# A change to a kernel

A Trainium2 kernel in raw Bass. Each change is traced through the code before it is run; then its result is given, and at the end why.

## The inputs

From the reference program:

~~~python
kernel_name = 'mk_metaformer_d1_conv_nchw128_r4_4e395d'
_drawn_inputs = setup_inputs
def setup_inputs(seed: int=0):
    np.random.seed(seed)
    _w = jnp.asarray
    def _rec_inputs():
        import jax
        import jax.numpy as jnp
        _gk = jax.random.key(seed)
        x = -7.109e-05 + 0.9999 * jax.random.normal(jax.random.fold_in(_gk, 1), (8, 32, 64, 64), jnp.float32)
        return x
    x = _rec_inputs()
    def _L0_conv_setup():
        import jax, jax.numpy as jnp
        import numpy as np
        HEADS = 4
        WS = 8
        EPS = 1e-06
        key = jax.random.key(seed)
        k1, k2, k3 = jax.random.split(key, 3)
        B, C, H, W = (8, 32, 64, 64)
        x = jax.random.normal(k1, (B, C, H, W), dtype=jnp.float32)
        norm_w = jnp.ones((C,), dtype=jnp.float32)
        norm_b = jnp.zeros((C,), dtype=jnp.float32)
        qkv_w = jax.random.normal(k2, (3 * C, C), dtype=jnp.float32) * C ** (-0.5)
        qkv_b = jnp.zeros((3 * C,), dtype=jnp.float32)
        proj_w = jax.random.normal(k3, (C, C), dtype=jnp.float32) * C ** (-0.5)
        proj_b = jnp.zeros((C,), dtype=jnp.float32)
        return {'x': x, 'norm_w': norm_w, 'norm_b': norm_b, 'qkv_w': qkv_w, 'qkv_b': qkv_b, 'proj_w': proj_w, 'proj_b': proj_b}
    _L0_conv_all = _L0_conv_setup()
    _L0_conv_in = {k: v for k, v in _L0_conv_all.items() if k in ('norm_w', 'norm_b', 'qkv_w', 'qkv_b', 'proj_w', 'proj_b')}
    del _L0_conv_all
    def _L0_ffn_setup():
        import jax, jax.numpy as jnp
        import numpy as np
        B, N, D, C, E, K = (8, 2048, 32, 32, 8, 2)
        key = jax.random.key(seed)
        k0, k1, k2 = jax.random.split(key, 3)
        x = jax.random.normal(k0, (B, N, D), dtype=jnp.float32)
        router_w = jax.random.normal(k1, (D, E), dtype=jnp.float32) * 0.05
        router_b = jnp.zeros((E,), dtype=jnp.float32)
        expert_w = jax.random.normal(k2, (E, D, C), dtype=jnp.float32) * (1.0 / np.sqrt(D))
        expert_b = jnp.zeros((E, C), dtype=jnp.float32)
        return {'x': x, 'router_w': router_w, 'router_b': router_b, 'expert_w': expert_w, 'expert_b': expert_b}
    _L0_ffn_all = _L0_ffn_setup()
    _L0_ffn_in = {k: v for k, v in _L0_ffn_all.items() if k in ('router_w', 'router_b', 'expert_w', 'expert_b')}
    del _L0_ffn_all
    return {'x': x, 'L0_conv_norm_w': _L0_conv_in['norm_w'], 'L0_conv_norm_b': _L0_conv_in['norm_b'], 'L0_conv_qkv_w': _L0_conv_in['qkv_w'], 'L0_conv_qkv_b': _L0_conv_in['qkv_b'], 'L0_conv_proj_w': _L0_conv_in['proj_w'], 'L0_conv_proj_b': _L0_conv_in['proj_b'], 'L0_ffn_router_w': _L0_ffn_in['router_w'], 'L0_ffn_router_b': _L0_ffn_in['router_b'], 'L0_ffn_expert_w': _L0_ffn_in['expert_w'], 'L0_ffn_expert_b': _L0_ffn_in['expert_b']}
def setup_inputs(seed=0):
    import zlib
    import numpy as np
    out = dict(_drawn_inputs(seed))
    spreads = {'L0_conv_norm_w': (1.0, 0.2),
     'L0_conv_norm_b': (0.0, 0.1),
     'L0_conv_qkv_b': (0.0, 0.1),
     'L0_conv_proj_b': (0.0, 0.1),
     'L0_ffn_router_b': (0.0, 0.1),
     'L0_ffn_expert_b': (0.0, 0.1)}
    factors = {}
    for name, (base, spread) in spreads.items():
        noise = np.random.default_rng([zlib.crc32(name.encode()), seed]).standard_normal(out[name].shape)
        drawn = base * np.exp(spread * noise) if base else spread * noise
        out[name] = jnp.asarray(drawn.astype(out[name].dtype))
    for name, factor in factors.items():
        out[name] = (out[name] * factor).astype(out[name].dtype)
    return out
~~~

## The kernel

This version passes the check below. Parts that the changes do not touch are left out, as marked.

~~~python
from contextlib import ExitStack
import concourse.bass as bass
from concourse import mybir
B, C, H, W = 8, 32, 64, 64
HEADS, WS, E = 4, 8, 8
D = C // HEADS
TOK = WS * WS
NW = W // WS
P = 128
IMG = P // C
GROUPS = B // IMG
CHUNK = WS * W
BANDS = H // WS
CHUNKS = GROUPS * BANDS
QUAD = 4
QUADS = CHUNKS // QUAD
PAIRS = IMG // 2
HALVES = HEADS // 2
# ... lines 19 to 29 stand in the diff
ALU = mybir.AluOpType
ACT = mybir.ActivationFunctionType
AX = mybir.AxisListType
def metaformer_block(nc, io):
    x_v = io["x"].rearrange("(g b) c y x -> g (b c) (y x)", b=IMG)
    out_v = io["out"].rearrange("(g b) c (n y) x -> (b c) g n (y x)", b=IMG, y=WS)
    with ExitStack() as ctx:
        def sb(name, shape, dt=F32):
            return ctx.enter_context(nc.sbuf_tensor(name, shape, dt))
        def sem(name):
            return ctx.enter_context(nc.semaphore(name))
        stage = sb("stage", [P, CHUNKS * CHUNK])
# ... lines 42 to 48 stand in the diff
        window_work = sb("window_work", [P, 4 * CHUNK])
        shifted = window_work[:, :].rearrange("p (s n) -> p s n", s=4)
        shifted_unit = window_work[:, :].rearrange("p (u s g k) -> p u (s g) k", u=2, s=2, k=TOK)
        out_sb = sb("out_sb", [P, 2, CHUNK])
        v_cols = sb("v_cols", [P, 2, NW * IMG * HALVES, 2, 2, D])
        v_flat = v_cols[:].rearrange("p u g b n d -> p (u g b n d)")
# ... lines 55 to 63 stand in the diff
        inst_s = sb("inst_s", [P, CHUNKS])
        inst_t = sb("inst_t", [P, CHUNKS])
        x_cur = sb("x_cur", [P, CHUNK])
# ... lines 67 to 73 stand in the diff
        o_norm = sb("o_norm", [P, 2, 8, 32])
        o_chan = sb("o_chan", [P, CHUNK])
        gate_parts = sb("gate_parts", [P, SPLITS, CHUNK], BF16)
        gate_rows = sb("gate_rows", [P, QUADS * QUAD * CHUNK], BF16)
        logit, logit_t, g_a, g_b, g_mask1, g_mask2, g_rest, gate_t = (
            v_flat[:, k * CHUNK:(k + 1) * CHUNK] for k in range(8))
        small = sb("small", [P, 9, CHUNK // E])
        weights = sb("weights_sb", [P, io["weights"].shape[1]])
        const, at = {}, 0
        for n, dims in WEIGHTS:
            cols = dims[0] * (dims[1] if len(dims) > 1 else 1)
            const[n] = weights[:, at:at + cols]
            if len(dims) > 1:
                const[n] = const[n].rearrange("p (a n) -> p a n", a=dims[0])
# ... lines 88 to 97 stand in the diff
        score_banks = psum[:, 2:6, :]
        x_loaded = [sem(f"x_loaded{q}") for q in range(QUADS)]
        x_start_loaded = sem("x_start_loaded")
        first_loaded = sem("first_loaded")
        weights_loaded = sem("weights_loaded")
        gate_in_loaded = sem("gate_in_loaded")
        filled = sem("filled")
        x_win_ready = sem("x_win_ready")
        def norm_sems(tag):
            return {n: sem(f"{tag}_{n}") for n in
                    ("centred_ps", "squared", "var_ps", "std_ready", "rstd_ready", "rstd_ps", "normed")}
        ln1, ln2 = norm_sems("ln1"), norm_sems("ln2")
        stats_done = sem("stats_done")
        inst_step = sem("inst_step")
        inst_std = sem("inst_std")
# ... lines 113 to 118 stand in the diff
        v_ps = sem("v_ps")
        q_done = sem("q_done")
# ... lines 121 to 123 left out
        score_ps = sem("score_ps")
# ... lines 125 to 136 left out
        gate_step = sem("gate_step")
        gate_exp = sem("gate_exp")
        gates_in = [sem(f"gates_in{j}") for j in range(QUAD)]
        x_rep_in = [sem(f"x_rep_in{u}") for u in range(2)]
        x_rep_pool = sem("x_rep_pool")
# ... lines 142 to 145 left out
        y_step = sem("y_step")
        summed = sem("summed")
# ... lines 148 to 158 stand in the diff
            per = BANDS // QUAD
            start = 2 * CHUNK
            sp.dma_start(stage[:, 0:start], x_v[0, :, 0:start]).then_inc(x_start_loaded, 16)
            for q in range(QUADS):
                skip = start if q == 0 else 0
                sp.dma_start(stage[:, q * QUAD * CHUNK + skip:(q + 1) * QUAD * CHUNK],
                             x_v[q // per, :, (q % per) * QUAD * CHUNK + skip:(q % per + 1) * QUAD * CHUNK]
                             ).then_inc(x_loaded[q], 16)
            def move_gates(ats):
                for j, at in enumerate(ats):
                    for s in range(SPLITS):
                        sp.dma_start(gate_rows[32 * s:32 * s + 32, bass.ds(at, CHUNK)],
                                     gate_parts[32 * j:32 * j + 32, s, :]).then_inc(gates_in[j], 16)
# ... lines 172 to 184 stand in the diff
                used0, used1 = sp.snap(q * (2 * QUAD) + (4 + Y)), sp.snap(q * (2 * QUAD) + (8 + Y))
                split = sp.snap(q * GATE_OPS + (2 * GATE_OPS + ONE))
                ats = [sp.snap(q * (QUAD * CHUNK) + (QUAD + j) * CHUNK) for j in range(QUAD)]
                sp.wait_ge(y_step, used0)
                repeat_tokens(ats[0], 0)
                sp.wait_ge(gate_step, split)
                move_gates(ats)
                sp.wait_ge(y_step, used1)
                repeat_tokens(ats[2], 1)
        @block.gpsimd
        def _(pool):
            pool.sem_inc(out_free, OUT)
            pool.sem_inc(pool_scaled, PS)
            pool.memset(v_flat, 0.0).then_inc(filled, 1)
            pool.wait_ge(filled, 1)
            for b in range(2):
                pool.memset(v_cols[b * 64:b * 64 + 64, :, :, b, 1, :].rearrange("p u g d -> p (u g) d"),
                            1.0).then_inc(filled, 1)
                pool.wait_ge(filled, 2 + b)
            pool.wait_ge(x_start_loaded, 16)
            for q in range(QUADS):
                pool.wait_ge(x_loaded[q], 16)
                with pool.Fori(q * QUAD, (q + 1) * QUAD) as c:
                    pool.tensor_copy(
                        x_win[:, bass.ds(c * CHUNK, CHUNK)].rearrange("p (win y x) -> p win y x", win=NW, y=WS),
# ... lines 210 to 215 stand in the diff
                    pool.wait_ge(x_rep_in[j // 2], quad * REPEATS[j // 2] + REPEATS[j // 2])
                pool.wait_ge(gate_copied, c * 2 + (i + 1))
                pool.wait_ge(y_step, c * 2 + (i + 1))
                pool.tensor_tensor(scaled[i * IMG], x_rep[:, j // 2, 0, j % 2, :], gate_copy[i][:, :],
                                   ALU.mult).then_inc(pool_scaled, 1)
            def store(quad, half, j):
                c = quad * (2 * QUAD) + (half * QUAD + j)
                pool.wait_ge(summed, c + (1 + SUM))
                pool.dma_start(out_v[:, bass.ds(quad, 1), half * QUAD + j, :].rearrange("p a n -> p (a n)"),
                               out_sb[:, j % 2, :]).then_inc(stored, 16)
            def left(quad, half, j):
                pool.wait_ge(stored, quad * (2 * QUAD * 16) + (half * QUAD + j + 1) * 16)
                pool.sem_inc(out_free, 1)
            def repeat_tokens(quad, b):
# ... lines 230 to 237 stand in the diff
                        scale(i * 2 + u, j, 0)
                        if j >= 1:
# ... lines 240 to 249 left out
        def cols(half):
            return slice(0, CHUNK) if half is None else slice(half * CHUNK // 2, (half + 1) * CHUNK // 2)
        def centre(pe, sems, quad, j, source, half=None, banks=(0, 1)):
            c = quad * QUAD + j
            if half != 1:
                pe.wait_ge(sems["squared"], c + (1 + XC - len(banks)))
            one = nc.tensor.matmul(bank[banks[j % len(banks)]][:, cols(half)], const["c_centre"][:, :], source(c, half),
# ... lines 257 to 279 stand in the diff
            act.wait_ge(sems["centred_ps"], c + 1)
            nc.scalar.activation(target[:, bass.ds(c * CHUNK, CHUNK)], centred[:, :], ACT.Copy)
            if j == 0:
                act.wait_ge(sems["var_ps"], quad + ONE)
            nc.scalar.activation(squares[:, j, :], centred[:, :], ACT.Square).then_inc(sems["squared"], 1)
# ... lines 285 to 291 stand in the diff
            nc.vector.reciprocal(rstd[:, :], std[:, :]).then_inc(sems["rstd_ready"], 1)
        def normalise(dve, sems, quad, j, target, banks):
            c = quad * QUAD + j
            at = bass.ds(c * CHUNK, CHUNK)
# ... lines 296 to 302 stand in the diff
        def _(pe):
            for s, k in ((proj_ps, ONE), (ln1["var_ps"], ONE), (ln2["var_ps"], ONE),
                         (ln1["rstd_ps"], ONE), (ln2["rstd_ps"], ONE)):
                pe.sem_inc(s, k)
            pe.sem_inc(y_step, Y)
            pe.sem_inc(turned_ps, TURNED)
# ... lines 309 to 316 stand in the diff
                        pe.wait_ge(x_start_loaded, 16)
                    if j == (2 if q == 0 else 0):
# ... lines 319 to 332 stand in the diff
                pe.wait_ge(x_cur_ready, m + 1)
                pe.wait_ge(x2_done, m + 1)
                nc.tensor.matmul(bank[0][:, :], const["c_wq"][:, :], x_cur[:, :],
                                 start=True, stop=True).then_inc(q_ps, 1)
            def keys(m):
                pe.wait_ge(q_done, m + 1)
                nc.tensor.matmul(bank[0][:, :], const["c_wk"][:, :], x_cur[:, :],
                                 start=True, stop=True).then_inc(k_ps, 1)
            def values(m):
                pe.wait_ge(k_done, m + 1)
                for w in range(NW):
                    for hl in range(2):
                        last = nc.tensor.matmul(bank[SHARED][64 * hl:64 * hl + 64, w * 64:w * 64 + 64],
                                                x_cur[:, w * TOK:w * TOK + TOK], const["c_wv"][:, hl, :],
                                                start=True, stop=True)
                last.then_inc(v_ps, 1)
            def scores(m, u, hf):
# ... lines 350 to 353 left out
                for pp in range(2):
                    for par in range(2):
                        win = hf * 4 + pp * 2 + par
                        for b in range(IMG):
                            rows = slice(C * b, C * b + C)
                            last = nc.tensor.matmul(score_banks[64 * par:64 * par + 64, b, pp * 256:pp * 256 + 256],
                                                    q_two[rows, u, win * TOK:win * TOK + TOK],
                                                    k_head[rows, u, :, win * TOK:win * TOK + TOK], start=True, stop=True)
                last.then_inc(score_ps, 1)
            def turn(n, v):
# ... lines 364 to 367 left out
                for half_b in range(2):
                    for hh in range(HALVES):
                        k = half_b * HALVES + hh
                        at = pp * 256 + hh * P
                        last = nc.tensor.transpose(bank[TURN_BANKS[v % 2]][:, k * P:k * P + P],
                                                   shifted[:, unit % 2 * 2 + half_b, at:at + P], const["c_ident"][:, :])
                last.then_inc(turned_ps, 1)
            def weigh(n, u, v):
# ... lines 376 to 381 left out
                for par in range(2):
                    for hh in range(HALVES):
                        for half_b in range(2):
                            b, win = ip * 2 + half_b, hf * 4 + pp * 2 + par
                            at, k = hh * 256 + (win % 4) * TOK, half_b * HALVES + hh
                            last = nc.tensor.matmul(
# ... lines 388 to 391 left out
                last.then_inc(pv_ps, 1)
# ... lines 393 to 399 left out
            def chunk(m, u, first=False, final=False):
                before = (m - 1, 1 - u)
                for hf in range(2):
# ... lines 403 to 415 left out
                    elif hf == 0:
                        pe.wait_ge(x2_done, CHUNKS - 2 + X2)
                        pe.wait_ge(v_done, CHUNKS * 2)
# ... lines 419 to 434 left out
                    if hf == 1 and not first:
                        if final:
                            pe.wait_ge(ln2["std_ready"], 1 + ONE)
# ... lines 438 to 440 left out
                    turn(m, 4 * hf + 1)
                    if behind:
# ... lines 443 to 456 stand in the diff
                chunk(i * 2 + 2, 0)
            chunk(CHUNKS - 1, 1, final=True)
            turn(CHUNKS - 1, NW - 2)
# ... lines 460 to 480 stand in the diff
                at = c * CHUNK
                if deep and not (enter and k < 2):
# ... lines 483 to 486 left out
                elif k in (2, 6):
                    pe.wait_ge(gate_copied, c * 2 + (k // IMG + 1))
                else:
                    pe.wait_ge(scaled_done, c * DVE_UNITS + {0: 1, 1: 2, 3: 3, 4: 4, 5: 5, 7: 6}[k])
# ... lines 491 to 518 stand in the diff
                    pe.wait_ge(gates_in[j], quad * (SPLITS * 16) + SPLITS * 16)
                    for k in range(2 * IMG):
# ... lines 521 to 547 stand in the diff
        @block.scalar
        def _(act):
            for sems in (ln1, ln2):
                act.sem_inc(sems["squared"], XC)
                act.sem_inc(sems["std_ready"], ONE)
            act.sem_inc(exp_done, EXP)
            act.dma_start(weights[:, 0:first_cols], io["weights"][:, 0:first_cols]).then_inc(first_loaded, 16)
            act.dma_start(weights[:, first_cols:], io["weights"][:, first_cols:]).then_inc(weights_loaded, 16)
            act.dma_start(gate_in, io["gate_sel"]).then_inc(gate_in_loaded, 16)
# ... lines 557 to 570 left out
            def current(m):
                nc.scalar.activation(x_cur[:, :], act_all[:, bass.ds(m * CHUNK, CHUNK)], ACT.Identity,
                                     bias=inst_t[:, bass.ds(m, 1)], scale=inst_s[:, bass.ds(m, 1)]
# ... lines 574 to 578 left out
            def copy_keys(m):
                act.wait_ge(k_ps, m + 1)
                act.wait_ge(k_masks, m)
                nc.scalar.activation(k_sb[:, :], bank[0][:, :], ACT.Identity,
                                     bias=const["c_kb"][:, 0:1]).then_inc(k_done, 1)
            def mask_keys(m, u, h):
                if h == 0:
                    act.wait_ge(k_done, m + 1)
                one = nc.scalar.activation(k_head[:, u, h, :], k_sb[:, :], ACT.Copy,
                                           scale=const["c_masks"][:, IMG + h:IMG + h + 1])
                if h == HEADS - 1:
                    one.then_inc(k_masks, 1)
            def copy_values(m, u):
                act.wait_ge(v_ps, m + 1)
                for hl in range(2):
                    nc.scalar.activation(v_cols[64 * hl:64 * hl + 64, u, :, hl, 0, :],
                                         bank[SHARED][64 * hl:64 * hl + 64, :].rearrange("p (g d) -> p g d", d=D),
                                         ACT.Copy).then_inc(v_done, 1)
            def exps(n, w):
                act.wait_ge(turned_ps, n * NW + (w + 1 + TURNED))
                nc.scalar.activation(probs[:, w % 4, :], bank[TURN_BANKS[w % 2]][:, :], ACT.Exp).then_inc(exp_done, 1)
# ... lines 600 to 636 left out
            act.wait_ge(x_win_ready, CHUNKS)
# ... lines 638 to 641 left out
            act.wait_ge(filled, 3)
# ... lines 643 to 651 left out
            def layer_norm(quad):
                for j in range(QUAD):
                    square(act, ln2, quad, j, t_norm)
                deviations(act, ln2, quad, const["c_eps"][:, 1:2])
            def gate_exps(quad):
                act.wait_ge(gate_step, quad * GATE_OPS + (10 + ONE))
                nc.scalar.activation(small[:, 5, :], small[:, 4, :], ACT.Exp).then_inc(gate_exp, 1)
            def gate_logits(quad):
                act.wait_ge(logits_ps, quad + 1)
# ... lines 661 to 676 stand in the diff
                c = quad * QUAD + j
                act.wait_ge(gate_ps, c * 8 + (i * IMG + 1))
                act.wait_ge(pool_scaled, c * 2 + (i + 1))
                nc.scalar.activation(gate_copy[i][:, :], bank[4][:, :], ACT.Copy).then_inc(gate_copied, 1)
            def mixture(quad, gate_next=False, norm_next=False):
                if gate_next:
                    gate_logits(quad + 1)
                for j in range(QUAD):
                    for i in range(2):
                        copy_gates(quad, j, i)
                        if norm_next and j == 0:
                            square(act, ln2, quad + 2, 2 * i, t_norm)
                            square(act, ln2, quad + 2, 2 * i + 1, t_norm)
                        if norm_next and (j, i) == (1, 0):
                            deviations(act, ln2, quad + 2, const["c_eps"][:, 1:2])
# ... lines 692 to 703 stand in the diff
            mixture(QUADS - 2, gate_next=True)
            mixture(QUADS - 1)
        @block.vector
        def _(dve):
            for s, k in ((ln1["normed"], NORMED), (ln2["normed"], NORMED), (x2_done, X2),
                         (scaled_done, SC), (summed, SUM), (gate_step, ONE),
                         (ln1["rstd_ready"], ONE), (ln2["rstd_ready"], ONE)):
                dve.sem_inc(s, k)
            def statistics(c):
                dve.wait_ge(ln1["normed"], c + (1 + NORMED))
                nc.vector.bn_stats(stats[:, bass.ds(c, 1), :].rearrange("p a s -> p (a s)"),
                                   act_all[:, bass.ds(c * CHUNK, CHUNK)]).then_inc(stats_done, 1)
# ... lines 716 to 719 left out
            def instance_affine(g):
                dve.wait_ge(inst_std, g + 1)
                nc.vector.reciprocal(inst[:, 1, g:g + 1], inst[:, 0, g:g + 1]).then_inc(inst_step, 1)
# ... lines 723 to 729 left out
                at = slice(g * BANDS, (g + 1) * BANDS)
                nc.vector.tensor_copy(inst_s[:, at], inst[:, 2, g:g + 1].to_broadcast([P, BANDS]))
                nc.vector.tensor_scalar(inst_t[:, at], inst[:, 3, g:g + 1].to_broadcast([P, BANDS]),
                                        -1.0, const["c_nb"][:, 0:1], ALU.mult, ALU.add).then_inc(affine_ready, 1)
            def first_norm(quad):
                for j in range(QUAD):
# ... lines 736 to 742 stand in the diff
                reciprocals_first(q + 1)
                first_norm(q)
                for j in range(QUAD):
                    statistics(q * QUAD + j)
            dve.wait_ge(weights_loaded, 16)
            nc.vector.tensor_scalar(qb_scaled[:, :], const["c_qb"][:, :], SCALE, None, ALU.mult)
# ... lines 749 to 751 left out
            first_norm(QUADS - 2)
            for j in range(QUAD):
                statistics((QUADS - 2) * QUAD + j)
            for j in range(QUAD):
                normalise(dve, ln1, QUADS - 1, j, act_all, LN1_BANKS)
                if j >= 1:
                    statistics((QUADS - 1) * QUAD + j - 1)
# ... lines 759 to 764 stand in the diff
            nc.vector.tensor_copy(gate_sel[:, :], gate_in)
            def shift(m, hf, ip):
                unit = hf * 2 + ip
                dve.wait_ge(score_ps, m * 2 + (hf + 1))
# ... lines 769 to 772 left out
                nc.vector.tensor_tensor(shifted_unit[:, unit % 2, :, :], t,
                                        neg_max[:, unit, :].unsqueeze(2).to_broadcast([P, 2 * PAIRS * HEADS, TOK]),
                                        ALU.add).then_inc(shifted_done, 1)
            def divide(n, hf):
                dve.wait_ge(pv_ps, n * NW + (4 * hf + 4))
                t = o_tok[:, hf, :, :]
                nc.vector.transpose(t.rearrange("p g c -> p (g c)"), bank[OUT_BANK][:, :]).then_inc(o_turned, 1)
# ... lines 780 to 783 left out
                for p in range(PAIRS):
                    last = nc.vector.tensor_tensor(
# ... lines 786 to 789 left out
                last.then_inc(o_normed, 1)
            def turn_back(n, hf):
                dve.wait_ge(o_normed, n * 2 + (hf + 1))
                dve.wait_ge(proj_ps, n + ONE)
                nc.vector.transpose(o_chan[:, hf * 256:hf * 256 + 256],
                                    o_norm[:, hf, :, :].rearrange("p g c -> p (g c)")).then_inc(o_back, 1)
            def residual(n, bank_at=0):
                dve.wait_ge(proj_ps, n + 1 + ONE)
                at = bass.ds(n * CHUNK, CHUNK)
                nc.vector.scalar_tensor_tensor(out=act_all[:, at], in0=bank[bank_at][:, :], scalar=proj_bias[:, 0:1],
                                               in1=x_win[:, at], op0=ALU.add, op1=ALU.add).then_inc(x2_done, 1)
# ... lines 801 to 832 left out
            def gates(quad, n):
                dve.wait_ge(gate_step, quad * GATE_OPS + (n + ONE))
                if n == 1:
                    one = v.transpose(logit_t, logit)
                elif n == 2:
                    one = v.tensor_reduce(small[:, best, :], g(logit_t), AX.X, ALU.max)
                elif n == 3:
                    one = v.tensor_tensor(g(g_a), g(logit_t), wide(best), ALU.is_equal)
                elif n == 4:
                    one = v.tensor_tensor(g(g_b), g(g_a), rank8, ALU.mult)
                elif n == 5:
                    one = v.tensor_reduce(small[:, best_rank, :], g(g_b), AX.X, ALU.max)
                elif n == 6:
                    one = v.tensor_tensor(g(g_mask1), g(g_b), wide(best_rank), ALU.is_equal)
                elif n == 7:
                    one = v.scalar_tensor_tensor(out=g_rest, in0=g_mask1, scalar=FAR, in1=logit_t,
                                                 op0=ALU.mult, op1=ALU.add)
                elif n == 8:
                    one = v.tensor_reduce(small[:, second, :], g(g_rest), AX.X, ALU.max)
                elif n == 9:
                    one = v.tensor_tensor(small[:, gap, :], small[:, second, :], small[:, best, :], ALU.subtract)
                elif n == 10:
                    one = v.tensor_tensor(g(g_a), g(g_rest), wide(second), ALU.is_equal)
                elif n == 11:
                    one = v.tensor_tensor(g(g_b), g(g_a), rank8, ALU.mult)
                elif n == 12:
                    one = v.tensor_reduce(small[:, second_rank, :], g(g_b), AX.X, ALU.max)
                elif n == 13:
                    one = v.tensor_tensor(g(g_mask2), g(g_b), wide(second_rank), ALU.is_equal)
                elif n == 14:
                    dve.wait_ge(gate_exp, quad + 1)
                    one = v.tensor_scalar(small[:, total, :], small[:, e_gap, :], 1.0, None, ALU.add)
                elif n == 15:
                    one = v.reciprocal(small[:, p_best, :], small[:, total, :])
                elif n == 16:
                    one = v.tensor_tensor(small[:, p_second, :], small[:, e_gap, :], small[:, p_best, :], ALU.mult)
                elif n == 17:
                    one = v.tensor_tensor(g(g_a), g(g_mask1), wide(p_best), ALU.mult)
                elif n == 18:
                    one = v.tensor_tensor(g(g_b), g(g_mask2), wide(p_second), ALU.mult)
                elif n == 19:
# ... lines 874 to 880 stand in the diff
                one.then_inc(gate_step, 1)
            def combine(quad, j):
# ... lines 883 to 885 left out
                nc.vector.tensor_tensor(
# ... lines 887 to 889 left out
                    ALU.add).then_inc(summed, 1)
            def mixture(quad, gate_next=False, norm_next=False):
                for j in range(QUAD):
                    c = quad * QUAD + j
                    if j % 2 == 0:
                        dve.wait_ge(x_rep_in[j // 2], quad * REPEATS[j // 2] + REPEATS[j // 2])
                    if j == 2:
                        dve.wait_ge(x_rep_pool, quad * (POOL_IMAGES * IMG * 16) + POOL_IMAGES * IMG * 16)
# ... lines 898 to 927 left out
def _layout(i):
    import numpy as np
    f = np.float32
    eye = np.eye(IMG, dtype=f)
# ... lines 932 to 934 left out
    def per_image(block):
        out = np.zeros((IMG, block.shape[0], IMG, block.shape[1]), f)
        for b in range(IMG):
            out[b, :, b, :] = block
        return out.reshape(IMG * block.shape[0], IMG * block.shape[1])
    def column(v):
        return np.tile(v, IMG).reshape(P, 1)
# ... lines 942 to 960 stand in the diff
    for b in range(4):
        masks[b, :, :, b] = 1
# ... lines 963 to 970 stand in the diff
        "c_qb": column(qkv_b[0]), "c_kb": column(qkv_b[1]), "c_vb": column(qkv_b[2]),
# ... lines 972 to 981 stand in the diff
def kernel(**inputs):
    import numpy as _np
# ... lines 984 to 994 left out
~~~

## The check

Each version is built for the chip and then run in the instruction-level simulator with its race detector on. The run must end, and the outputs must be finite and agree with the reference within bounds. A version can fail by a data race, a semaphore race, a deadlock, NaN or inf, wrong values, a read of memory that it has not written, or a refusal by the build. The simulator fills memory that was never written with NaN and refuses most reads of bytes that still belong to an earlier tile.

## Change 1, to the kernel above

~~~diff
--- before.py
+++ after.py
@@ -19,11 +19,13 @@
 SPLITS = 3
 SCALE = float(D) ** -0.5
 EPS_CONV, EPS_FFN, EPS_INST = 1e-6, 1e-5, 1e-6
-WEIGHTS = (("c_centre", (P,)), ("c_mean", (C,)), ("c_spread", (QUAD, P)), ("c_eps", (3,)),
+PIECES = 8
+PIECE = CHUNK // PIECES
+WEIGHTS = (("c_centre", (P,)), ("c_mean", (PIECES, C)), ("c_eps", (3,)), ("c_spread", (PIECES, P)),
            ("c_wq", (P,)), ("c_wk", (P,)), ("c_wv", (2, IMG * C // 2)), ("c_qb", (1,)), ("c_kb", (1,)), ("c_vb", (1,)),
            ("c_wp", (P,)), ("c_pb", (1,)), ("c_nw", (1,)), ("c_nb", (1,)), ("c_masks", (IMG + HEADS,)),
-           ("c_ident", (P,)), ("c_router", (QUAD, P)), ("c_rb", (1,)), ("c_rank", (E,)),
-           ("c_we", (2, C)), ("c_eb", (QUAD, P)))
+           ("c_ident", (P,)), ("c_router", (C,)), ("c_rb", (1,)), ("c_rank", (E,)),
+           ("c_we", (2, C)), ("c_eb", (2, C)), ("c_fold", (P,)))
 FAR = -3.0e38
 F32 = mybir.dt.float32
 BF16 = mybir.dt.bfloat16
@@ -42,7 +44,7 @@
         x_win = sb("x_win", [P, CHUNKS * CHUNK])
         act_all = sb("act_all", [P, CHUNKS * CHUNK])
         half = 2 * IMG * CHUNK
-        q_two = stage[:, 0:2 * CHUNK].rearrange("p (u n) -> p u n", u=2)
+        q_two = sb("q_two", [P, 2, CHUNK])
         k_head = stage[:, half:2 * half].rearrange("p (u h n) -> p u h n", u=2, h=HEADS)
         x_rep = stage[:, :].rearrange("p (v b j n) -> p v b j n", v=2, b=IMG, j=2)
         t_norm = x_win
@@ -55,9 +57,9 @@
         squares = sb("squares", [P, QUAD, CHUNK])
         probs = sb("probs", [P, 4, CHUNK])
         scaled = [(shifted if k < IMG else probs)[:, k % IMG, :] for k in range(2 * IMG)]
-        std = sb("std", [P, CHUNK])
-        rstd = sb("rstd", [P, CHUNK])
-        rstd_first = probs[:, :, :].rearrange("p s n -> p (s n)")
+        std = sb("std", [P, PIECE])
+        rstd = sb("rstd", [P, PIECE])
+        rstd_first = sb("rstd_first", [P, QUADS, PIECE])
         stats = sb("stats", [P, CHUNKS, 6])
         moments = sb("moments", [P, GROUPS, 2])
         inst = sb("inst", [P, 4, GROUPS])
@@ -67,7 +69,6 @@
         q_sb = sb("q_sb", [P, CHUNK])
         k_sb = sb("k_sb", [P, CHUNK])
         neg_max = sb("neg_max", [P, 4, 2 * PAIRS * HEADS])
-        gate_f32 = sb("gate_f32", [P, QUADS * CHUNK])
         gate_copy = [q_sb, k_sb]
         o_tok = sb("o_tok", [P, 2, 16, 32])
         o_rden = sb("o_rden", [P, 2, 32])
@@ -88,10 +89,11 @@
             at += cols
             if n == "c_eps":
                 first_cols = at
-        gate_in = gate_f32[:, 0:2 * IMG * P]
+        gate_in = out_sb[:, :, :].rearrange("p u n -> p (u n)")
         gate_sel = sb("gate_sel_sb", [P, 2 * IMG * P], BF16)
         qb_scaled = sb("qb_scaled", [P, 1])
         proj_bias = sb("proj_bias", [P, 1])
+        experts_sb = sb("experts_sb", [P, 2, C])
         psum = ctx.enter_context(nc.psum_tensor("psum", [P, 8, 512], F32))
         bank = [psum[:, i, :] for i in range(8)]
         SHARED, OUT_BANK, TURN_BANKS = 0, 1, (6, 7)
@@ -113,6 +115,7 @@
         affine_ready = sem("affine_ready")
         bias_ps = sem("bias_ps")
         biases_ready = sem("biases_ready")
+        experts_ready = sem("experts_ready")
         x_cur_ready = sem("x_cur_ready")
         q_ps = sem("q_ps")
         k_ps = sem("k_ps")
@@ -148,11 +151,11 @@
         stored = sem("stored")
         out_free = sem("out_free")
         XC, NORMED, X2, TURNED, EXP, SC, Y, PS, SUM, OUT, ONE = 2, 4, 3, 2, 2, 2, 2, 2, 2, 2, 1
-        GATE_OPS = 26
+        GATE_OPS = 25
         POOL_IMAGES = 1
         REPEATS = (IMG * IMG * 16, (IMG - POOL_IMAGES) * IMG * 16)
         DVE_UNITS = 2 * IMG - 2
-        ACT_STEPS = (0, 21, 22, 24)
+        ACT_STEPS = (0, 21, 23)
         block = ctx.enter_context(nc.Block())
         @block.sync
         def _(sp):
@@ -172,13 +175,14 @@
             def repeat_tokens(at, pair):
                 for b in range(IMG if pair == 0 else IMG - POOL_IMAGES):
                     for e in range(IMG):
-                        sp.dma_start(x_rep[32 * e:32 * e + 32, pair, b, :, :].rearrange("p j n -> p (j n)"),
-                                     t_norm[32 * b:32 * b + 32, bass.ds(at, 2 * CHUNK)]).then_inc(x_rep_in[pair], 16)
+                        sp.dma_start(x_rep[32 * e:32 * e + 31, pair, b, :, :].rearrange("p j n -> p (j n)"),
+                                     t_norm[32 * b:32 * b + 31, bass.ds(at, 2 * CHUNK)]).then_inc(x_rep_in[pair], 16)
             first = [j * CHUNK for j in range(QUAD)]
             sp.wait_ge(ln2["normed"], QUAD + NORMED)
+            sp.wait_ge(filled, 5)
             repeat_tokens(first[0], 0)
+            sp.wait_ge(filled, 6)
             repeat_tokens(first[2], 1)
-            sp.wait_ge(filled, 4)
             sp.wait_ge(gate_step, GATE_OPS + ONE)
             move_gates(first)
             with sp.Fori(0, QUADS - 1) as q:
@@ -210,6 +214,11 @@
                         stage[:, bass.ds(c * CHUNK, CHUNK)].rearrange("p (y win x) -> p win y x", win=NW, y=WS),
                     ).then_inc(x_win_ready, 1)
             pool.memset(gate_rows[:, :], 0.0).then_inc(filled, 1)
+            pool.wait_ge(ln1["centred_ps"], CHUNKS)
+            pool.memset(stage[:, 0:half], 1.0).then_inc(filled, 1)
+            pool.wait_ge(score_ps, 2 * CHUNKS)
+            pool.memset(stage[:, half:2 * half], 1.0).then_inc(filled, 1)
+            pool.wait_ge(filled, 6)
             def scale(quad, j, i):
                 c = quad * QUAD + j
                 if j % 2 == 0 and i == 0:
@@ -230,8 +239,8 @@
                 at = (quad * QUAD + 2) * CHUNK
                 pool.wait_ge(y_step, quad * (2 * QUAD) + Y)
                 for e in range(IMG):
-                    pool.dma_start(x_rep[32 * e:32 * e + 32, 1, b, :, :].rearrange("p j n -> p (j n)"),
-                                   t_norm[32 * b:32 * b + 32, bass.ds(at, 2 * CHUNK)]).then_inc(x_rep_pool, 16)
+                    pool.dma_start(x_rep[32 * e:32 * e + 31, 1, b, :, :].rearrange("p j n -> p (j n)"),
+                                   t_norm[32 * b:32 * b + 31, bass.ds(at, 2 * CHUNK)]).then_inc(x_rep_pool, 16)
             with pool.Fori(0, QUADS // 2) as i:
                 for u in range(2):
                     for j in range(QUAD):
@@ -257,23 +266,28 @@
                                    start=True, stop=True)
             if half != 0:
                 one.then_inc(sems["centred_ps"], 1)
-        def variances(pe, sems, quad, at=2):
-            pe.wait_ge(sems["std_ready"], quad + ONE)
-            pe.wait_ge(sems["squared"], quad * QUAD + (QUAD + XC))
-            for j in range(QUAD):
-                last = nc.tensor.matmul(bank[at][32 * j:32 * j + 32, :], const["c_mean"][:, :], squares[:, j, :],
-                                        start=True, stop=True)
-            last.then_inc(sems["var_ps"], 1)
-        def spread(pe, sems, quad, j, banks, half=None, rhs=None):
-            c = quad * QUAD + j
-            if j == 0:
+        def variances(pe, sems, quad, at=2, pieces=range(PIECES)):
+            if pieces[0] == 0:
+                pe.wait_ge(sems["std_ready"], quad + ONE)
+                pe.wait_ge(sems["squared"], quad * QUAD + (QUAD + XC))
+            for r in pieces:
+                for j in range(QUAD):
+                    last = nc.tensor.matmul(bank[at][32 * j:32 * j + 32, 0:PIECE], const["c_mean"][:, r, :],
+                                            squares[:, j, r * PIECE:r * PIECE + PIECE],
+                                            start=(r == 0), stop=(r == PIECES - 1), skip_group_check=True)
+            if pieces[-1] == PIECES - 1:
+                last.then_inc(sems["var_ps"], 1)
+        def spread(pe, sems, quad, js, banks, source, pieces=range(PIECES)):
+            if pieces[0] == 0:
                 pe.wait_ge(sems["rstd_ready"], quad + (1 + ONE))
-            if half != 1:
-                pe.wait_ge(sems["normed"], c + (1 + NORMED - len(banks)))
-            one = nc.tensor.matmul(bank[banks[j % len(banks)]][:, cols(half)], const["c_spread"][:, j, :],
-                                   rstd[:, cols(half)] if rhs is None else rhs, start=True, stop=True)
-            if half != 0:
-                one.then_inc(sems["rstd_ps"], 1)
+                pe.wait_ge(sems["normed"], quad * QUAD + (js[-1] + 1 + NORMED - len(banks)))
+            for r in pieces:
+                for j in js:
+                    rows = slice(32 * j, 32 * j + 32)
+                    one = nc.tensor.matmul(bank[banks[j % len(banks)]][:, r * PIECE:r * PIECE + PIECE],
+                                           const["c_spread"][rows, r, :], source[rows, :], start=True, stop=True)
+                    if r == PIECES - 1:
+                        one.then_inc(sems["rstd_ps"], 1)
         def square(act, sems, quad, j, target, banks=(0, 1)):
             c = quad * QUAD + j
             centred = bank[banks[j % len(banks)]]
@@ -285,7 +299,7 @@
         def deviations(act, sems, quad, eps, at=2):
             act.wait_ge(sems["var_ps"], quad + (1 + ONE))
             act.wait_ge(sems["rstd_ready"], quad + ONE)
-            nc.scalar.activation(std[:, :], bank[at][:, :], ACT.Sqrt, bias=eps).then_inc(sems["std_ready"], 1)
+            nc.scalar.activation(std[:, :], bank[at][:, 0:PIECE], ACT.Sqrt, bias=eps).then_inc(sems["std_ready"], 1)
         def reciprocals(dve, sems, quad):
             dve.wait_ge(sems["std_ready"], quad + (1 + ONE))
             dve.wait_ge(sems["rstd_ps"], quad * QUAD + ONE)
@@ -296,7 +310,7 @@
             dve.wait_ge(sems["rstd_ps"], c + (1 + ONE))
             nc.vector.tensor_tensor(target[:, at], target[:, at], bank[banks[j % len(banks)]][:, :],
                                     ALU.mult).then_inc(sems["normed"], 1)
-        LN1_BANKS, LN2_BANKS, LN2_FIRST = (3, 4, 5, 6), (3, 0, 1), (3, 4, 5)
+        LN1_BANKS, LN2_BANKS, LN2_FIRST = (3, 4, 5, 6), (3, 0, 1), (2, 3, 4, 5)
         def gate_bank(k, deep):
             return bank[(4, 5, 0, 1)[k % 4] if deep else 4 + k % 2][:, :]
         @block.tensor
@@ -309,8 +323,8 @@
             def natural(c, half):
                 return stage[:, bass.ds(c * CHUNK, CHUNK)].rearrange("p (y win x) -> p win y x", win=NW, y=WS)
             pe.wait_ge(first_loaded, 16)
-            def spread_first(quad, j):
-                spread(pe, ln1, quad, j, LN1_BANKS, rhs=rstd_first[:, bass.ds(quad * CHUNK, CHUNK)])
+            def spread_first(quad, pieces=range(PIECES)):
+                spread(pe, ln1, quad, range(QUAD), LN1_BANKS, rstd_first[:, quad, :], pieces)
             for q in range(2):
                 for j in range(QUAD):
                     if q == 0 and j == 0:
@@ -319,14 +333,15 @@
                         pe.wait_ge(x_loaded[q], 16)
                     centre(pe, ln1, q, j, natural)
                 variances(pe, ln1, q)
+            pe.wait_ge(weights_loaded, 16)
             for q in range(2, QUADS):
                 pe.wait_ge(x_loaded[q], 16)
-            with pe.Fori(0, QUADS - 2) as q:
                 for j in range(QUAD):
-                    spread_first(q, j)
-                    centre(pe, ln1, q + 2, j, natural)
-                variances(pe, ln1, q + 2)
-            pe.wait_ge(weights_loaded, 16)
+                    centre(pe, ln1, q, j, natural)
+                    spread_first(q - 2, range(2 * j, 2 * j + 2))
+                variances(pe, ln1, q)
+            nc.tensor.matmul(bank[7][:, C * 2:C * 4], const["c_fold"][:, :],
+                             const["c_we"].rearrange("p a n -> p (a n)"), start=True, stop=True)
             nc.tensor.matmul(bank[7][:, 0:1], const["c_wp"][:, :], const["c_vb"][:, :],
                              start=True, stop=True).then_inc(bias_ps, 1)
             def queries(m):
@@ -443,14 +458,13 @@
                         weigh(*at, back - 1)
                     if hf == 0 and final:
                         centre(pe, ln2, 0, 3, tokens, banks=(SHARED,))
-            for j in range(QUAD):
-                spread_first(QUADS - 2, j)
+            spread_first(QUADS - 2)
             queries(0)
             keys(0)
             values(0)
-            for j in range(QUAD):
-                spread_first(QUADS - 1, j)
+            spread_first(QUADS - 1)
             pe.wait_ge(biases_ready, 1)
+            pe.wait_ge(experts_ready, 1)
             chunk(0, 0, first=True)
             with pe.Fori(0, CHUNKS // 2 - 1) as i:
                 chunk(i * 2 + 1, 1)
@@ -460,21 +474,19 @@
             weigh(CHUNKS - 1, 1, NW - 4)
             turn(CHUNKS - 1, NW - 1)
             weigh(CHUNKS - 1, 1, NW - 3)
-            spread(pe, ln2, 0, 0, LN2_FIRST)
             weigh(CHUNKS - 1, 1, NW - 2)
-            spread(pe, ln2, 0, 1, LN2_FIRST)
             weigh(CHUNKS - 1, 1, NW - 1)
-            for j in (2, 3):
-                spread(pe, ln2, 0, j, LN2_FIRST)
-            def router(quad, j, half=None):
-                pe.wait_ge(ln2["normed"], quad * QUAD + (j + 1 + NORMED))
-                if j == 0 and half != 1:
+            spread(pe, ln2, 0, range(QUAD), LN2_FIRST, rstd)
+            def router(quad, half=None):
+                if half != 1:
+                    pe.wait_ge(ln2["normed"], quad * QUAD + (QUAD + NORMED))
                     pe.wait_ge(ln2["std_ready"], quad + (1 + ONE))
                 at = cols(half)
-                one = nc.tensor.matmul(bank[2][:, at], const["c_router"][:, j, :],
-                                       t_norm[:, bass.ds((quad * QUAD + j) * CHUNK + at.start, at.stop - at.start)],
-                                       start=(j == 0), stop=(j == QUAD - 1), skip_group_check=True)
-                if j == QUAD - 1 and half != 0:
+                for j in range(QUAD):
+                    start = (quad * QUAD + j) * CHUNK
+                    one = nc.tensor.matmul(bank[2][32 * j:32 * j + 32, at], const["c_router"][:, :],
+                                           t_norm[:, start + at.start:start + at.stop], start=True, stop=True)
+                if half != 0:
                     one.then_inc(logits_ps, 1)
             def spread_gates(quad, j, k, deep, enter):
                 c = quad * QUAD + j
@@ -491,28 +503,27 @@
                 nc.tensor.matmul(gate_bank(k, deep), gate_sel[:, k * P:(k + 1) * P], gate_rows[:, bass.ds(at, CHUNK)],
                                  start=True, stop=True).then_inc(gate_ps, 1)
             def experts(quad, j, eh):
+                if eh == 0:
+                    pe.wait_ge(summed, quad * QUAD + (j + 1))
                 pe.wait_ge(scaled_done, (quad * QUAD + j) * DVE_UNITS + (DVE_UNITS // 2 * (eh + 1) + SC))
                 pe.wait_ge(pool_scaled, (quad * QUAD + j) * 2 + (eh + 1 + PS))
                 for b in range(IMG):
-                    last = nc.tensor.matmul(bank[6 + j % 2][32 * b:32 * b + 32, :], const["c_we"][:, eh, :],
-                                            scaled[eh * IMG + b], start=False, stop=(eh == 1),
+                    last = nc.tensor.matmul(bank[6 + j % 2][32 * b:32 * b + 32, :], experts_sb[:, eh, :],
+                                            scaled[eh * IMG + b], start=(eh == 0), stop=(eh == 1),
                                             skip_group_check=True)
                 last.then_inc(y_step, 1)
-            def bias(quad, j):
-                pe.wait_ge(summed, quad * QUAD + (j + 1))
-                nc.tensor.matmul(bank[6 + j % 2][:, :], const["c_eb"][:, j, :],
-                                 gate_f32[:, bass.ds(quad * CHUNK, CHUNK)],
-                                 start=True, stop=False, skip_group_check=True)
             def next_norm(quad, at):
                 if at < 2 * QUAD:
                     centre(pe, ln2, quad, at // 2, tokens, half=at % 2)
-                if at == 8:
-                    pe.wait_ge(gate_step, (quad - 1) * GATE_OPS + (1 + ONE))
-                    variances(pe, ln2, quad)
-                if 0 <= at - 11 < 2 * QUAD:
-                    spread(pe, ln2, quad, (at - 11) // 2, LN2_BANKS, half=(at - 11) % 2)
-                if 0 <= at - 20 < 2 * QUAD:
-                    router(quad, (at - 20) % QUAD, half=(at - 20) // QUAD)
+                if at in (8, 9):
+                    if at == 8:
+                        pe.wait_ge(gate_step, (quad - 1) * GATE_OPS + (1 + ONE))
+                    variances(pe, ln2, quad, pieces=range(4 * (at - 8), 4 * (at - 7)))
+                if 11 <= at < 19:
+                    js, part = ((0, 1), (2, 3))[(at - 11) // 4], (at - 11) % 4
+                    spread(pe, ln2, quad, js, LN2_BANKS, rstd, range(2 * part, 2 * part + 2))
+                if at in (20, 21):
+                    router(quad, half=at - 20)
             def mixture(quad, norm_next=False, enter=False):
                 late = 0 if norm_next else 1
                 for j in range(QUAD):
@@ -521,27 +532,23 @@
                         spread_gates(quad, j, k, not norm_next, enter and j == 0)
                         if k == 1 + late and j >= 1:
                             experts(quad, j - 1, 1)
-                        if k == 3:
-                            bias(quad, j)
                         if k == 5 + late:
                             experts(quad, j, 0)
                         if norm_next:
                             next_norm(quad + 2, j * 2 * IMG + k)
                 experts(quad, QUAD - 1, 1)
-            for j in range(QUAD):
-                router(0, j)
+            router(0)
             project(CHUNKS - 1, at=5)
             pe.wait_ge(x2_done, CHUNKS - 1 + X2)
             for j in range(QUAD):
                 centre(pe, ln2, 1, j, tokens)
             pe.wait_ge(gate_step, 1 + ONE)
             variances(pe, ln2, 1)
-            for j in range(QUAD):
-                spread(pe, ln2, 1, j, LN2_BANKS)
-            for j in range(QUAD):
-                router(1, j)
+            for js in ((0, 1), (2, 3)):
+                spread(pe, ln2, 1, js, LN2_BANKS, rstd)
+            router(1)
             pe.wait_ge(x2_done, CHUNKS + X2)
-            with pe.Fori(0, QUADS - 2) as q:
+            for q in range(QUADS - 2):
                 mixture(q, norm_next=True)
             mixture(QUADS - 2, enter=True)
             mixture(QUADS - 1)
@@ -661,16 +668,13 @@
                 nc.scalar.activation(logit, bank[2][:, :], ACT.Identity, bias=const["c_rb"][:, 0:1]
                                      ).then_inc(gate_step, 1)
             def gate_copies(quad, step, first=False):
-                if step != 22:
-                    act.wait_ge(gate_step, quad * GATE_OPS + (step + ONE))
-                if step == 22 and not first:
+                act.wait_ge(gate_step, quad * GATE_OPS + (step + ONE))
+                if step == 21 and not first:
                     for j in range(QUAD):
                         act.wait_ge(gates_in[j], quad * (SPLITS * 16))
                 if step == 21:
-                    one = nc.scalar.activation(gate_f32[:, bass.ds(quad * CHUNK, CHUNK)], g_rest, ACT.Copy)
-                if step == 22:
                     one = nc.scalar.activation(gate_parts[:, 0, :], g_rest, ACT.Copy)
-                if step == 24:
+                if step == 23:
                     one = nc.scalar.activation(gate_parts[:, 1, :], g_a, ACT.Copy)
                 one.then_inc(gate_step, 1)
             def copy_gates(quad, j, i):
@@ -692,12 +696,12 @@
                         if gate_next and (j, i) == (1, 0):
                             gate_exps(quad + 1)
                         if gate_next and (j, i) == (2, 1):
-                            for step in (21, 22, 24):
+                            for step in (21, 23):
                                 gate_copies(quad + 1, step)
             gate_logits(0)
             layer_norm(1)
             gate_exps(0)
-            for step in (21, 22, 24):
+            for step in (21, 23):
                 gate_copies(0, step, first=True)
             with act.Fori(0, QUADS - 2) as q:
                 mixture(q, gate_next=True, norm_next=True)
@@ -736,7 +740,7 @@
                     normalise(dve, ln1, quad, j, act_all, LN1_BANKS)
             def reciprocals_first(quad):
                 dve.wait_ge(ln1["std_ready"], quad + (1 + ONE))
-                nc.vector.reciprocal(rstd_first[:, bass.ds(quad * CHUNK, CHUNK)], std[:, :]
+                nc.vector.reciprocal(rstd_first[:, bass.ds(quad, 1), :].rearrange("p a n -> p (a n)"), std[:, :]
                                      ).then_inc(ln1["rstd_ready"], 1)
             reciprocals_first(0)
             with dve.Fori(0, QUADS - 2) as q:
@@ -759,6 +763,8 @@
             dve.wait_ge(bias_ps, 1)
             nc.vector.tensor_tensor(proj_bias[:, :], bank[7][:, 0:1], const["c_pb"][:, :],
                                     ALU.add).then_inc(biases_ready, 1)
+            nc.vector.tensor_tensor(experts_sb[:, :, :], bank[7][:, C * 2:C * 4].rearrange("p (a n) -> p a n", a=2),
+                                    const["c_eb"], ALU.add).then_inc(experts_ready, 1)
             statistics(CHUNKS - 1)
             instance_moments(1)
             dve.wait_ge(gate_in_loaded, 16)
@@ -874,7 +880,7 @@
                     one = v.tensor_tensor(gate_t, g_a, g_b, ALU.add)
                 elif n == 20:
                     one = v.transpose(g_rest, gate_t)
-                elif n == 23:
+                elif n == 22:
                     one = v.tensor_tensor(g_a, g_rest, gate_parts[:, 0, :], ALU.subtract)
                 elif n == GATE_OPS - 1:
                     one = v.tensor_tensor(gate_parts[:, 2, :], g_a, gate_parts[:, 1, :], ALU.subtract)
@@ -942,19 +948,20 @@
     wv = np.zeros((IMG, C, 2, IMG, HALVES, D), f)
     for b in range(IMG):
         wv[b, :, :, b] = qkv[2].T.reshape(C, HALVES, 2, D).transpose(0, 2, 1, 3)
-    eb = np.zeros((QUAD, IMG, E, QUAD, IMG, C), f)
-    for j in range(QUAD):
-        for b in range(IMG):
-            eb[j, b, :, j, b, :] = w["ffn_expert_b"]
-    spread = np.zeros((QUAD, IMG, E, QUAD, IMG, C), f)
-    router = np.zeros((IMG, C, QUAD, QUAD, IMG, E), f)
+    eb = np.zeros((IMG, C, 2, C), f)
+    eb[:, C - 1] = w["ffn_expert_b"].reshape(2, IMG, C).transpose(1, 0, 2)
+    mean = np.zeros((IMG, C, PIECES, IMG, PIECES), f)
+    spread = np.zeros((QUAD, IMG, PIECES, PIECES, IMG, C), f)
+    router = np.zeros((IMG, C, IMG, E), f)
     for b in range(IMG):
-        for j in range(QUAD):
-            router[b, :, j, j, b, :] = w["ffn_router_w"]
+        router[b, :, b, :] = w["ffn_router_w"]
+        for r in range(PIECES):
+            mean[b, :, r, b, r] = f(1 / C)
+            spread[:, b, r, r, b, :] = 1
+    fold = np.eye(C, dtype=f)
+    fold[C - 1, :] -= 1
     gate = np.zeros((QUAD, IMG, E, 2, IMG, IMG, C), f)
     for b in range(IMG):
-        for j in range(QUAD):
-            spread[j, b, 0, j, b, :] = 1
         for e in range(E):
             gate[:SPLITS, b, e, e // 4, b, e % 4, :] = 1
     masks = np.zeros((IMG, HEADS, D, IMG + HEADS), f)
@@ -963,8 +970,7 @@
         masks[:, b, :, IMG + b] = 1
     c = {
         "c_centre": per_image(np.eye(C, dtype=f) - f(1 / C)),
-        "c_mean": np.repeat(per_image(np.full((C, 1), 1 / C, f)), E, axis=1),
-        "c_spread": spread.reshape(P, QUAD, P),
+        "c_mean": mean.reshape(P, PIECES, C), "c_spread": spread.reshape(P, PIECES, P),
         "c_eps": np.tile(np.array([EPS_CONV, EPS_FFN, EPS_INST], f), (P, 1)),
         "c_ident": np.eye(P, dtype=f),
         "c_wq": per_image(qkv[0].T), "c_wk": per_image(qkv[1].T), "c_wv": wv.reshape(P, 2, IMG * HALVES * D),
@@ -972,10 +978,10 @@
         "c_wp": per_image(w["conv_proj_w"].T), "c_pb": column(w["conv_proj_b"]),
         "c_nw": column(w["conv_norm_w"]), "c_nb": column(w["conv_norm_b"]),
         "c_masks": masks.reshape(P, IMG + HEADS),
-        "c_router": router.reshape(P, QUAD, P), "c_rb": np.tile(w["ffn_router_b"], P // E).reshape(P, 1),
+        "c_router": router.reshape(P, C), "c_rb": np.tile(w["ffn_router_b"], P // E).reshape(P, 1),
         "c_rank": np.tile(np.arange(E, 0, -1, dtype=f), (P, 1)),
         "c_we": w["ffn_expert_w"].reshape(2, P, C).transpose(1, 0, 2),
-        "c_eb": eb.reshape(P, QUAD, P),
+        "c_eb": eb.reshape(P, 2, C), "c_fold": per_image(fold),
     }
     return {"x": np.asarray(i["x"]), "gate_sel": gate.reshape(P, 2 * IMG * P),
             "weights": np.concatenate([c[n].reshape(P, -1) for n, _ in WEIGHTS], axis=1)}
~~~

### Trace

1. Inventory, in diff order.
- Constants: `PIECES = 8`, `PIECE = 64`; `c_mean` is [P,8,32], `c_spread` [P,8,128] and now after `c_eps`, `c_router` [P,32], `c_eb` [P,2,32], new `c_fold`.
- Buffers: `q_two`, `rstd_first`, `experts_sb` are new; `std` and `rstd` shrink; `gate_f32` goes; `gate_in` aliases `out_sb`.
- Counts: `GATE_OPS = 25`, `ACT_STEPS = (0, 21, 23)`, new `experts_ready`.
- SP and Pool: repeats copy 31 rows of 32; two memsets set `stage` to 1.0, raising `filled` to 5 and 6.
- PE: `variances`, `spread`, `router` are rewritten, `bias` removed, a fold matmul added in bank 7, two loops unrolled.
- ACT, DVE, host layout: new step numbers, the `experts_sb` addition, new weight arrays.

2. Variance values. In quadrant j, r=0 starts the group and r=1..7 accumulate in columns 0:64. `mean[b, :, r, b, r] = f(1 / C)` puts piece r of image b in row 32j+8b+r, and other rows gain zero. The Trainium skill's PSUM page makes the zero region bank × written quadrant, so the four j groups interleave safely. `next_norm` splits them over at=8 and 9; between them go only gate matmuls in banks 4/5 and experts in 6/7. Bank 2 keeps its bits.

3. Spread values. `const["c_spread"][rows, r, :]` has K=32, and `spread[:, b, r, r, b, :] = 1` takes row 8b+r to the 32 channels of image b. The output is columns 64r:64r+64, covering 512. Start partitions 0, 32, 64, 96 are legal. Do different row tiles hit one bank together? LN1 uses 3,4,5,6 for j=0..3. LN2_FIRST uses 2,3,4,5. LN2 calls use 3,0 and then 1,3; the second call waits for normed 4q+3+1+4-3 = 4q+5, and with preset 4 that means j=0 has been read from bank 3. Closed.

4. First call of a later LN2 quad: its normed wait is 4q+1+1+4-3 = 4q+3, or 4q-1 completed normalises, one short of the previous j=3 in bank 3. The `rstd_ready` wait adds the reciprocal of this quad, and the previous quad's router needed all four normalises. For q=2, `router(1)` waits 4+4+4 = 12, hence eight done. Bank 3 is free.

5. LN1 loop. q=2 centres chunks 8..11 and spreads quad 0 two pieces at a time; rstd_ps rises after j=3. DVE trip 0 needs std_ready of quad 1, whose variances preceded the loop, then quad 0's spread. Trip 1 needs variances(2), issued before q=3. At q=3, spread(1) wants normed 8, so four done, which trip 0 supplies. No cycle. `c_spread` is outside `first_cols`, but `pe.wait_ge(weights_loaded, 16)` now precedes the loop. The last two quads spread after it, with normed waits of 12 and 16 (8 and 12 done), which DVE supplies without PE's later attention work.

6. LN2 quad 0. Bank 0 held the variances; `rstd_ready` follows `deviations`, which read it. `router(0)` overwrites bank 2 only after normed 8, four done. `project(..., at=5)` follows, so bank 5 has been read too. Moving the spreads behind the last two `weigh` calls delays DVE; the weigh waits are partly left out, but nothing printed makes ACT's exps wait for a normalise.

7. Does the mixture schedule deadlock? For j=0 rstd_ps now arrives at at=14 instead of 12, and the router wants all four normalises at at=20 instead of 23. Whether DVE has them by then depends on where its mixture places `normalise`, and those lines are left out. The last spread still ends at at=18. This stays a risk without a finding.

8. Fold algebra. `fold[C - 1, :] -= 1` makes row 31 equal to -1 for columns 0..30 and 0 for column 31. The matmul with `c_fold` as the stationary operand gives W_c - W_31 for c<31 and 0 for c=31. `eb[:, C - 1]` adds the expert bias in row 31, with expert 4·eh+e at block e. Normalised channels sum to zero, as `c_centre` removes the mean and the printed path has no affine after it. Thus 31 channels plus a ones row times the gate give gate·(W t + bias). Rounding is fp32 size.

9. Fold order. The fold matmul writes bank 7 columns 64:128, then the bias matmul clears bits, not data. The Trainium skill's TensorE page has matmuls complete in order, so `bias_ps` on the second covers both. DVE has waited for weights and reads one PSUM input. PE waits for `biases_ready` and `experts_ready` before `chunk(0, 0, first=True)` can reuse bank 7. Closed.

10. Ones row. 0:4096 of `stage` is pair 0 of `x_rep`, 4096:8192 pair 1. The first memset waits for sixteen ln1 centres, which cover PE's reads of `stage[:, 0:half]`; `q_two` no longer lives there. The second waits for `score_ps` 32, the last `k_head` read. SP waits for filled 5 before pair 0 and 6 before pair 1; Pool waits for 6 before its own DMAs. Later repeats write rows 0..30 of each block only, so row 31 stays 1.0.

11. Is the first memset ordered after Pool's own `tensor_copy` reads of `stage`? No wait on `x_win_ready` stands between them. Both are Pool instructions on all partitions; the GPSIMD page says core k serves partitions 16k..16k+15 of each and starts the next after its share, and its warned hazard is a read of another core's partitions. Each core overwrites only what it has itself read, behind the gate_rows memset. Physically ordered; a stricter race detector would be the remaining danger. The second memset follows scores, which needed ACT past `x_win_ready`.

12. Gate steps: 0 logits, 1..20, 21 ACT part 0, 22 DVE remainder, 23 ACT part 1, 24 DVE part 2. That is 25 increments. The `gates_in` guard moved to 21 with the first write of `gate_parts`. SP's `2 * GATE_OPS + ONE` follows.

13. Router: four M=32 outputs fill rows 32j, the old layout with row 8b+e. Each has its own quadrant. Half 1 clears bits only. After unrolling, the plain slice `start + at.start` uses Python integers.

14. Experts: `start=(eh == 0)` replaces the bias matmul; the `summed` wait moved along, and eh=0 precedes eh=1 on a bank. `gate_in` needs 1024 columns and `out_sb` has 2·512; DVE reads it before its first combine. SBUF growth is offset by `gate_f32`, `std` and `rstd`.

15. Weighing: values, counts and bank reuse agree. The riskiest new access is the memset of `stage[:, 0:half]`, closed against PE by `pool.wait_ge(ln1["centred_ps"], CHUNKS)` and against Pool's copies by per-core order. The unseen DVE mixture placement is second. A pass is expected; a race report, then a deadlock, are the alternatives.

Verdict before the run: it passes the check (chance of passing: 73 in 100).

### Result

The version failed with a data race.

~~~text
RaceCondition: Single-core race (core 0)
WRITE(stage) without proper synchronization with prior op READ(stage) which is Pool instruction #8, but this WRITE is only synchronized with Pool instructions through #7.
Prior Instruction I-282 :  PL TensorCopy out=[dt.float32@x_win_set:R[Pool_tmp_289][[8192, 128], [1, 512]]] in=[dt.float32@stage_set:R[Pool_tmp_287][[8192, 128], [8, 8], [64, 8], [1, 8]]]  update:S[x_win_ready]++1
Current Instruction I-346 :  PL Memset wait:S[ln1_centred_ps]>=16 out=[dt.float32@stage_set:[[8192, 128], [1, 4096]]] mode=Const constant=1065353216  update:S[filled]++1
~~~

## Trying a fix

Step 11 asked this and leaned on per-core order; the detector demands a wait. The memset I-346 waits only for `ln1_centred_ps>=16`, PE's count, and covers Pool through #7, while copy I-282 is #8. `x_win_ready` must reach 16. The `filled` increments 5 and 6 likewise get a Pool wait between them.

~~~diff
--- before.py
+++ after.py
@@ -215,6 +215,8 @@
                     ).then_inc(x_win_ready, 1)
             pool.memset(gate_rows[:, :], 0.0).then_inc(filled, 1)
+            pool.wait_ge(x_win_ready, CHUNKS)
             pool.wait_ge(ln1["centred_ps"], CHUNKS)
             pool.memset(stage[:, 0:half], 1.0).then_inc(filled, 1)
+            pool.wait_ge(filled, 5)
             pool.wait_ge(score_ps, 2 * CHUNKS)
             pool.memset(stage[:, half:2 * half], 1.0).then_inc(filled, 1)
~~~

Sixteen copies raise `x_win_ready` to `CHUNKS`, so the first memset of `stage` now follows every Pool read of it. The wait for `filled` 5 counts five earlier Pool memsets. Both counts come from earlier Pool work, so neither wait can deadlock. What remains is a second fault that the early stop hid, chiefly in the partly omitted mixture schedule or in the 31-row repeats. Chance of passing: 72 in 100.

The patched version passed the check.

The run confirms that the patched version ends without a race (not run on a chip). The `x_win_ready` wait cures the fault for the check, giving up only the memset's freedom to overlap the copies. The `filled` wait meets nothing that the message named. SP waits for `filled` 5 before pair 0, and that wait does not count increment 6. Such an increment is safe when it is ordered after the wait or after the increments that the wait counted. Increment 6 is ordered after the increments that SP's wait counted. The 31-row repeats stay.

## Why change 1 failed

The rule comes from the message: a Pool write over bytes that an earlier Pool instruction reads needs a wait that covers that instruction's completion, or an explicit drain, and queue order is not accepted. PE raises `centred_ps` after reading `stage` itself, so it says nothing of Pool's copies. Before the change, the printed lines held no Pool compute write to `stage`.

Chip: both operands start at partition 0 and span 128 partitions, so each Q7 core overwrites only partitions whose share of the copy it did itself.

On a chip. Only the checker objects to this; by the code and the pages no harm to the result on a chip follows (not run).

The trace in hindsight. Step 11 went wrong in its closure. It noted that no wait on `x_win_ready` stands between the two accesses, then closed the case with "Physically ordered; a stricter race detector would be the remaining danger". Partition ownership was used to answer a question about the check, and the check includes a race detector.

The printed code showed the rule in use: `pool.memset(v_flat, 0.0).then_inc(filled, 1)` is followed by `pool.wait_ge(filled, 1)` before the next Pool memset of the same bytes, and each of those has its own wait. No such wait guarded the new write.

Step 10 listed for the first memset a wait that covers PE only, and step 15 repeated the closure. Step 7 named a possible deadlock; the patched version keeps the same mixture schedule and ran to the end, so that risk did not occur in the simulator.

To carry over. When a change adds a Pool write over bytes that earlier Pool instructions read, find a wait or an explicit drain that orders it after those instructions, such as a wait on a semaphore that they raise or on one that another engine raises after waiting for them; a semaphore that another engine raises without having waited for those instructions, and Pool's queue order, do not satisfy the race detector, even with identical partitions.
